# A change to a kernel

A Trainium2 kernel in raw Bass. Each change is traced through the code before it is run; then its result is given, and at the end why.

## The inputs

From the reference program:

~~~python
kernel_name = 'mk_seq_postln_d1_jaxref_r4_b9ac87'
~~~

The reference program's inputs, by name, type and shape:

~~~text
L0_attn_x: float32 [4, 1024, 256]
L0_attn_Wq: float32 [256, 256]
L0_attn_Wk: float32 [256, 256]
L0_attn_Wv: float32 [256, 512]
L0_attn_Wg: float32 [256, 512]
L0_attn_gk_w1: float32 [256, 16]
L0_attn_gk_w2: float32 [16, 256]
L0_attn_gk_b: float32 [256]
L0_attn_Wo: float32 [512, 256]
L0_attn_rms_w: float32 [128]
L0_ffn_w1_w: float32 [1024, 256]
L0_ffn_w1_s: float32 [1024]
L0_ffn_w2_w: float32 [1024, 256]
L0_ffn_w2_s: float32 [1024]
L0_ffn_h1_w: float32 [1024, 1024]
L0_ffn_h1_s: float32 [1024]
L0_ffn_h2_w: float32 [1024, 1024]
L0_ffn_h2_s: float32 [1024]
L0_ffn_w3_w: float32 [256, 1024]
L0_ffn_w3_s: float32 [256]
~~~

## The kernel

This version passes the check below. Parts that the changes do not touch are left out, as marked.

~~~python
import numpy as np
import concourse.bass as bass
from concourse import mybir
from contextlib import ExitStack
F32 = mybir.dt.float32
F32R = mybir.dt.float32r
I32 = mybir.dt.int32
ALU = mybir.AluOpType
ACT = mybir.ActivationFunctionType
AX = mybir.AxisListType.X
P = 128
B, T, D = 4, 1024, 256
H, HK, HV = 4, 64, 128
LR = 16
DV = H * HV
C = 128
NT = T // C
TOK = B * C
KC = D // P
HP = H // 2
G = HP * B
LEVELS = 7
HID = 1024
MC = HID // P
EPS = 1e-5
GATE_NORM = 16.0
NQ = HP * 8
NL = HP * 7
NG = 15
N123 = 2 * KC * HID + MC * D
NH = MC * HID
LOOKS = 4
NCHECK = NT * LOOKS
CW = (N123 + 2 * NH) // NCHECK
def level_masks():
    m = np.zeros((P, LEVELS, 64), np.float32)
    for l in range(LEVELS):
        s = 1 << l
        for col in range(64):
            block = col // s
            m[2 * s * block:2 * s * block + s, l, col] = 1.0
    return m
def build(nc, x, xT, w_attn, w_o, gk1, gk2, gk_b, rms_w, w123, wh1, wh2, s_in, w3_s, consts, level_mask, out):
    ctx = ExitStack()
    with ctx:
        def sem(name):
            return ctx.enter_context(nc.semaphore(name))
        def sb_in(scope):
            return lambda name, shape, dt=F32: scope.enter_context(nc.sbuf_tensor(name, shape, dt))
        sb = sb_in(ctx)
        ps = ctx.enter_context(nc.psum_tensor("ps", [P, 8, 512], F32))
        bank_g = [0, 1, 2]
        bank_x = 3
        bank_o = [4, 5]
# ... lines 55 to 57 left out
        def x1_tile(t):
            return x1[:, bass.ds(t * (B * D), B * D)]
        def x1_row(t, b):
            return x1[:, bass.ds(t * (B * D) + b * D, D)]
# ... lines 62 to 66 left out
        flag_i = sb("flag_i", [P, 1], I32)
# ... lines 68 to 77 left out
        rrms = small[:, 96:112]
        flag_p = small[:, 112:113]
        flag_f = small[:, 113:114]
        unequal = small[:, 120:120 + NCHECK]
# ... lines 82 to 111 left out
        rounded = a_("rounded", [P, CW], F32R)
        stage = a_("stage", [P, 2, CW])
        wo_hi = a_("wo_hi", [P, H, D], F32R)
        wo_lo = a_("wo_lo", [P, H, D], F32R)
        og = a_("og", [P, B, DV])
# ... lines 117 to 124 left out
        def total(l):
            n = C >> l
            if l == 0:
                return decay[:, :, :]
            flat = tot[:, :, :].rearrange("p g c -> p (g c)")
            return flat[:, tot_at[l]:tot_at[l] + G * n].rearrange("p (g n) -> p g n", g=G)
# ... lines 131 to 147 left out
        dw = nc.dram_tensor("dw", [P, N123 + 2 * NH], F32, kind="Internal").ap()
        consts_in = sem("consts_in")
        gates_in = sem("gates_in")
        wqk_in = sem("wqk_in")
        wrest_in = sem("wrest_in")
        copied = sem("copied")
        w123_in = sem("w123_in")
        wh1_in = sem("wh1_in")
        wh2_in = sem("wh2_in")
        stage_in = [sem("stage_in0"), sem("stage_in1")]
        rounded_done = sem("rounded_done")
        checked = sem("checked")
        flag_done = sem("flag_done")
# ... lines 161 to 191 left out
        og_ready = sem("og_ready")
# ... lines 193 to 201 left out
        rrms_done = sem("rrms_done")
# ... lines 203 to 205 left out
        flag_local = sem("flag_local")
        flag_all = sem("flag_all")
# ... lines 208 to 228 left out
        def wait_alone(eng, semaphore, value):
            eng.wait_ge(semaphore, value)
            eng.sem_inc(passed[eng.engine], 1)
        def g_vg(t, j):
            return t * NG + (7 + j)
        def g_next(t, j):
            return t * NG + (15 + j)
        @block.sync
        def _(sp):
# ... lines 238 to 246 left out
            sp.dma_start(rms[:], rms_w.partition_broadcast(P)).then_inc(consts_in, 16)
            sp.dma_start(w3s[:], w3_s.partition_broadcast(P)).then_inc(consts_in, 16)
            sp.dma_start(scales[:], s_in).then_inc(consts_in, 16)
            sp.dma_start(dw[:, 0:N123], w123).then_inc(copied, 16)
            sp.dma_start(dw[:, N123:N123 + NH], wh1).then_inc(copied, 16)
            sp.dma_start(dw[:, N123 + NH:], wh2).then_inc(copied, 16)
            sp.wait_ge(copied, 48)
            sp.dma_start(w123r[:].bitcast(F32), dw[:, 0:N123]).then_inc(w123_in, 16)
            def stage_piece(t, i, free=True):
                if free:
                    sp.wait_ge(checked, t * LOOKS + i - 1)
                sp.dma_start(stage[:, i % 2, :], dw[:, bass.ds(t * LOOKS * CW + i * CW, CW)]).then_inc(stage_in[i % 2], 16)
            def tile_loads(t, more_x=True, first=False):
                stage_piece(t, 0, free=not first)
                stage_piece(t, 1, free=not first)
                if more_x:
                    sp.wait_ge(x_split, t + 1)
                    sp.dma_start(xs[:], xT[bass.ds(t + 1, 1)].rearrange("o p c n -> (o p) c n")).then_inc(x_in, 16)
                if not first:
                    sp.wait_ge(y_out, t * B)
                sp.dma_start(xtok[:], x[:, bass.ds(t * C, C), :].rearrange("b p d -> p b d")).then_inc(xtok_in, 16)
                stage_piece(t, 2)
                stage_piece(t, 3)
            tile_loads(0, first=True)
            with sp.Fori(1, NT - 1) as t:
                tile_loads(t)
            tile_loads(NT - 1, more_x=False)
            sp.wait_ge(g_done, g_vg(NT - 1, 8))
            sp.wait_ge(lev_out, NT * NL)
            sp.dma_start(wh1r[:].bitcast(F32), dw[:, N123:N123 + NH].rearrange("p (c n) -> p c n", c=MC)).then_inc(wh1_in, 16)
            sp.wait_ge(o_done, NT * B)
            sp.dma_start(wh2r[:].bitcast(F32), dw[:, N123 + NH:].rearrange("p (c n) -> p c n", c=MC)).then_inc(wh2_in, 16)
            with sp.Fori(0, NT) as t:
                sp.wait_ge(y2_ready, t + 1)
# ... lines 281 to 284 left out
        def _(pe):
            def split_product(dst, pairs):
                n = 3 * len(pairs)
                i = 0
                for w_hi, w_lo, x_h, x_l in pairs:
                    for a, b in ((w_hi, x_h), (w_hi, x_l), (w_lo, x_h)):
                        last = nc.tensor.matmul(dst, a, b, start=i == 0, stop=i == n - 1)
                        i += 1
                return last
            def feature_group(n, j, t_is_first=False):
                if not (t_is_first and j < 3):
                    pe.wait_ge(g_out, n - 2)
# ... lines 297 to 310 left out
                last.then_inc(g_done, 1)
            def token_group(t, j):
                pe.wait_ge(g_out, g_vg(t, j) - 2)
                b = j % B
                off = 2 * D if j < B else 4 * D
                last = split_product(ps[:, bank_g[(7 + j) % 3], :], [
                    (x_hi[:, c, b * C:(b + 1) * C], x_lo[:, c, b * C:(b + 1) * C],
                     wa_hi[:, c, off:off + DV], wa_lo[:, c, off:off + DV]) for c in range(KC)])
                last.then_inc(g_done, 1)
            def level(t, l, first=False):
                s = 1 << l
                for hp in range(HP):
                    pe.wait_ge(q_ready, t * NQ + HP * l + hp + 1)
                    if l == 0:
                        pe.wait_ge(g_out, t * NG + 7)
                        if not first:
                            pe.wait_ge(st_out, t * B - 1 + hp)
                    else:
                        pe.wait_ge(k_ready, t * NL + HP * (l - 1) + hp + 1)
                        pe.wait_ge(lev_out, t * NL + HP * (l - 1) + hp + 1)
                    for b in range(B):
                        g = hp * B + b
                        right = q2[:, g, :, :].rearrange("p h (n s) -> p h n s", s=2 * s)[:, :, :, s:2 * s]
                        last = nc.tensor.matmul(ps[:, bank_s[hp], b * C:(b + 1) * C], k[:, g, :], right,
                                                start=True, stop=True)
                    last.then_inc(lev_done, 1)
            def diag(t):
                pe.wait_ge(qk_ready, t + 1)
                for g in range(G):
                    last = nc.tensor.matmul(ps[:, bank_x, 2 * g:2 * g + 2], qk[:, g, :], select,
                                            start=True, stop=True)
                last.then_inc(diag_done, 1)
            def transpose_o(t, b):
                if b == 0:
                    pe.wait_ge(diag_out, t + 2)
                else:
                    pe.wait_ge(ogt_lo_out, t * B + b)
                pe.wait_ge(og_ready, t * B + b + 1)
                for h in range(H):
                    last = nc.tensor.transpose(ps[:, bank_x, h * P:(h + 1) * P],
                                               og[:, b, h * P:(h + 1) * P], ident)
                last.then_inc(ogt_done, 1)
            def project_o(t, b):
                pe.wait_ge(ogt_lo_out, t * B + b + 1)
                if b >= 2:
                    pe.wait_ge(y_out, t * B + b - 1)
                split_product(ps[:, bank_o[b % 2], 0:D], [
                    (ogt_hi[:, h, :], ogt_lo[:, h, :], wo_hi[:, h, :], wo_lo[:, h, :])
                    for h in range(H)]).then_inc(wo_done, 1)
# ... lines 360 to 397 left out
            def transpose_x1(src):
                for c in range(KC):
                    for b in range(B):
                        last = nc.tensor.transpose(ps[:, 6 + c, b * C:(b + 1) * C], src(b, c), ident)
                    last.then_inc(tp_done, 1)
            def tile(t, first=False, last=False):
                if first:
                    pe.wait_ge(w_split, 2)
                    pe.wait_ge(consts_in, 5 * 16)
                token_group(t, 0)
                level(t, 0, first)
                diag(t)
                level(t, 1)
                if not first:
                    transpose_o(t - 1, 0)
                token_group(t, 1)
                for b in range(3):
                    level(t, 2 + b)
                    if not first:
                        project_o(t - 1, b)
                        transpose_o(t - 1, b + 1)
                    token_group(t, 2 + b)
                level(t, 5)
                if not first:
                    project_o(t - 1, 3)
                token_group(t, 5)
                level(t, 6)
                token_group(t, 6)
                token_group(t, 7)
                if last:
                    pe.wait_ge(lev_out, NT * NL)
                    transpose_x1(lambda b, c: x1[:, b * D + c * P:b * D + (c + 1) * P])
                    for b in range(B):
                        attend(t, b, first)
                    return
                transpose_k(t)
                nxt = lambda j: feature_group(g_next(t, j), j)
                attend(t, 0, first)
                pe.wait_ge(x_split, t + 2)
                nxt(0)
                new_state(t, 0)
                attend(t, 1, first)
                nxt(1)
                nxt(2)
                new_state(t, 1)
                attend(t, 2, first)
                nxt(3)
                new_state(t, 2)
                attend(t, 3, first)
                nxt(4)
                new_state(t, 3)
                nxt(5)
                nxt(6)
# ... lines 451 to 463 left out
            def ffn(exact):
# ... lines 465 to 474 left out
                def last_heads(b):
                    pe.wait_ge(og_ready, (NT - 1) * B + b + 1)
                    if b == 0:
                        pe.wait_ge(o_out, NT * B)
# ... lines 479 to 484 left out
                def last_project(b):
                    pe.wait_ge(ogt_lo_out, (NT - 1) * B + b + 1)
                    if b:
                        pe.wait_ge(y_out, (NT - 1) * B + b)
                    split_product(ps[:, bank_o[1], 0:D], [
                        (ogt_hi[:, h, :], ogt_lo[:, h, :], wo_hi[:, h, :], wo_lo[:, h, :])
                        for h in range(H)]).then_inc(wo_done, 1)
                def ffn_tile(t, first=False, last=False):
                    for m in range(MC):
                        if m >= 3:
                            pe.wait_ge(ha_ready, t * MC + m - 2)
                        elif first and m == 0:
                            pe.wait_ge(g_out, NT * NG)
                            pe.wait_ge(diag_out, NT)
                            pe.wait_ge(ogt_lo_out, (NT - 1) * B)
                        elif m < 2 and not first:
                            pe.wait_ge(gelu_done, t * 2 * MC - 2 + 2 * m)
                        def ready(c):
                            if m == 0:
                                pe.wait_ge(tp_lo, t * KC + c + 1)
                        bank = pair_1[m % 3]
                        product(ps[:, bank, :], w1r, x1t_hi, x1t_lo, m, ready)
                        product(ps[:, bank + 1, :], w2r, x1t_hi, x1t_lo, m,
                                lambda c: None).then_inc(f1_done, 1)
                        if first and 2 <= m < 6:
                            last_project(m - 2)
                        if first and 1 <= m < 5:
                            last_heads(m - 1)
                    if first:
                        pe.wait_ge(wh1_in, 16)
                    for m in range(MC):
                        if m < 4:
                            pe.wait_ge(ha_ready, t * MC + MC - 1 + m // 2)
                        else:
                            pe.wait_ge(gelu_done, t * 2 * MC + m - 3)
                        def ready(c):
                            if m == 0:
                                pe.wait_ge(lo_ready, t * 3 * MC + c + 1)
                        product(ps[:, m % 4, :], wh1r, ha_hi, ha_lo, m, ready).then_inc(f23_done, 1)
                    if first:
                        pe.wait_ge(wh2_in, 16)
                    for m in range(MC):
                        pe.wait_ge(gelu_done, t * 2 * MC + MC + m - 3)
                        def ready(c):
                            if m == 0:
                                pe.wait_ge(lo_ready, t * 3 * MC + MC + c + 1)
                        product(ps[:, m % 4, :], wh2r, hb_hi, hb_lo, m, ready).then_inc(f23_done, 1)
                    if not last:
                        pe.wait_ge(xcur_ready, t + 1)
                        transpose_x1(lambda b, c: xcur[:, b, c * P:(c + 1) * P])
                    if first:
                        pe.wait_ge(y_out, NT * B)
                    for b in range(B):
                        if not (first and b < 2):
                            pe.wait_ge(f4_out, t * B + b - 1)
                        i = 0
                        for c in range(MC):
                            if b == 0:
                                pe.wait_ge(lo_ready, t * 3 * MC + 2 * MC + c + 1)
                            for half in (ha_hi, ha_lo):
                                mm = nc.tensor.matmul(
                                    ps[:, 4 + b % 2, 0:D], as_is(half[:, c, b * C:(b + 1) * C]),
                                    as_is(w3r[:, c, :]), start=i == 0, stop=i == 2 * MC - 1)
                                i += 1
                        mm.then_inc(f4_done, 1)
# ... lines 550 to 553 left out
            pe.wait_ge(w123_in, 16)
            pe.wait_ge(flag_done, 1)
            odd_weights = pe.value_load(flag_i[0:1, 0:1], min_val=0, max_val=1)
            with pe.If(odd_weights == 0):
# ... lines 558 to 561 left out
        def _(act):
            chain = [0]
            def evacuate(n, j, dst, func, **kw):
                act.wait_ge(g_done, n + 1)
                nc.scalar.activation(dst, ps[0:dst.shape[0], bank_g[j % 3], :], func, **kw).then_inc(g_out, 1)
            def half(hp):
                return slice(hp * B, (hp + 1) * B)
            def feature_out(n, j, t=None):
                if j == 0:
                    if t is not None:
                        act.wait_ge(x1_done, t)
                    evacuate(n, j, r_sb, ACT.Copy)
                elif j < 3:
                    evacuate(n, j, gl[:, half(j - 1), :].rearrange("p b c -> p (b c)"), ACT.Identity,
                             bias=gkb_sb[:, j - 1:j])
                elif j < 5:
                    evacuate(n, j, q[:, half(j - 3), :].rearrange("p b c -> p (b c)"), ACT.Copy,
                             scale=HK ** -0.5)
                else:
                    evacuate(n, j, k[:, half(j - 5), :].rearrange("p b c -> p (b c)"), ACT.Copy)
            def softplus(t, n, first=False):
                act.preload_act_table_set("natural_log_exp_and_others")
                act.wait_ge(g_out, n)
                if not first:
                    act.wait_ge(diag_done, t)
                nc.scalar.activation(ex[:], gl[:], ACT.Abs).then_inc(act_chain, 1)
                act.wait_ge(act_chain, t * 2 + 1)
                nc.scalar.activation(ex[:], ex[:], ACT.Exp, scale=-1.0).then_inc(act_chain, 1)
                act.wait_ge(act_chain, t * 2 + 2)
                nc.scalar.activation(ex[:], ex[:], ACT.Ln, bias=1.0).then_inc(ln_g, 1)
            def decays(t):
                act.wait_ge(neg_g, t + 1)
                nc.scalar.activation(decay[:], ex[:], ACT.Exp, scale=1.0 / GATE_NORM).then_inc(decay_ready, 1)
            def hi_o(t, b):
                act.wait_ge(ogt_done, t * B + b + 1)
                nc.scalar.activation(ogt_hi[:].rearrange("p h c -> p (h c)"), ps[:, bank_x, :],
                                     ACT.Copy).then_inc(ogt_hi_out, 1)
            def v_out(t, b):
                evacuate(g_vg(t, b), 7 + b, v[:, b, :], ACT.Copy)
            def gate_out(t, b):
                evacuate(g_vg(t, 4 + b), 11 + b, gate[:, b, :], ACT.Silu)
            def square(t, b):
                act.wait_ge(o_done, t * B + b + 1)
                if b:
                    act.wait_ge(o_out, t * B + b)
                nc.scalar.activation(sq[:], ps[:, bank_o[b % 2], :], ACT.Square).then_inc(sq_done, 1)
            def x1_hi(t):
                for c in range(KC):
                    act.wait_ge(tp_done, t * KC + c + 1)
                    nc.scalar.activation(x1t_hi[:, c, :], ps[:, 6 + c, :], ACT.Copy).then_inc(tp_hi, 1)
            def root_heads(t):
                act.wait_ge(rms_in, t + 1)
                nc.scalar.activation(sroot, smean, ACT.Sqrt).then_inc(rms_root, 1)
            def tile(t, first=False, last=False):
                v_out(t, 0)
                if not first:
                    root_heads(t - 1)
                    hi_o(t - 1, 0)
                for b in range(1, 4):
                    v_out(t, b)
                    if not first:
                        hi_o(t - 1, b)
                for b in range(4):
                    gate_out(t, b)
                if not first:
                    act.wait_ge(ln_in, t)
                    nc.scalar.activation(sdev, vare, ACT.Sqrt).then_inc(ln_root, 1)
                if last:
                    x1_hi(0)
                    for b in range(B):
                        square(t, b)
                    return
                for hp in range(HP):
                    act.wait_ge(kt_done, t * HP + hp + 1)
                    nc.scalar.activation(kt[:, half(hp), :].rearrange("p b c -> p (b c)"),
                                         ps[:, bank_s[hp], :], ACT.Copy).then_inc(kt_out, 1)
                nxt = lambda j: feature_out(g_next(t, j), j, None if first else t)
                square(t, 0)
                nxt(0)
                square(t, 1)
                nxt(1)
                nxt(2)
                softplus(t + 1, g_next(t, 3))
                square(t, 2)
                nxt(3)
                decays(t + 1)
                square(t, 3)
                nxt(4)
                nxt(5)
                nxt(6)
            act.wait_ge(gates_in, 3 * 16)
            for j in range(3):
                feature_out(j, j)
            softplus(0, 3, first=True)
            for j in range(3, 7):
                feature_out(j, j)
# ... lines 658 to 662 left out
            def hi_part(t, m):
                act.wait_ge(ha_ready, t * MC + m + 1)
                nc.scalar.activation(ha_hi[:, m, :], hf[:, m % 2, :], ACT.Copy).then_inc(hi1_ready, 1)
            def gelu(t, layer, m):
                j = layer * MC + m
                act.wait_ge(f23_done, t * 2 * MC + (j - MC) + 1)
                act.wait_ge(lo_ready, t * 3 * MC + j - 1)
                nc.scalar.activation(hf[:, m % 2, :], ps[:, m % 4, :], ACT.Gelu,
                                     scale=scales[:, layer + 1, m:m + 1]).then_inc(gelu_done, 1)
            def last_heads_hi(b):
                act.wait_ge(ogt_done, (NT - 1) * B + b + 1)
                nc.scalar.activation(ogt_hi[:].rearrange("p h c -> p (h c)"), ps[:, bank_o[0], :],
                                     ACT.Copy).then_inc(ogt_hi_out, 1)
            def root_y2(n):
                act.wait_ge(ln2_in, n)
                nc.scalar.activation(sdev, vare, ACT.Sqrt).then_inc(ln2_root, 1)
            def ffn_tile(t, first=False, last=False):
                for m in range(MC):
                    act.wait_ge(f1_done, t * MC + m + 1)
                    if not (first and m < 2):
                        act.wait_ge(ha_ready, t * MC + m - 1)
                    nc.scalar.activation(sil[:, m % 2, :], ps[:, pair_1[m % 3], :], ACT.Silu,
                                         scale=scales[:, 0, m:m + 1]).then_inc(sil_done, 1)
                    if m:
                        hi_part(t, m - 1)
                    if first and 2 <= m < 6:
                        last_heads_hi(m - 2)
                hi_part(t, MC - 1)
                if first:
                    act.wait_ge(ln_in, NT)
                    nc.scalar.activation(sdev, vare, ACT.Sqrt).then_inc(ln_root, 1)
                else:
                    root_y2(t)
                for m in range(MC):
                    gelu(t, 1, m)
                for m in range(MC):
                    gelu(t, 2, m)
                if not last:
                    x1_hi(t + 1)
# ... lines 702 to 708 left out
        def _(dve):
            def split_x(t):
                dve.wait_ge(x_in, t * 16 + 16)
                nc.vector.tensor_copy(x_hi[:], xs[:]).then_inc(xh_done, 1)
                dve.wait_ge(xh_done, t + 1)
                nc.vector.tensor_tensor(x_lo[:], xs[:], x_hi[:].bitcast(F32), ALU.subtract).then_inc(x_split, 1)
            def start_q(t, hp, n_q):
# ... lines 716 to 721 left out
                op.then_inc(q_ready, 1)
            def level(t, l, first=False):
                s = 1 << l
                n = C // (2 * s)
                for hp in range(HP):
                    gs = slice(hp * B, (hp + 1) * B)
                    dve.wait_ge(lev_done, t * NL + HP * l + hp + 1)
                    dve.wait_ge(q_ready, t * NQ + HP * l + hp + 1)
                    if l or hp or not first:
                        dve.wait_ge(lev_out, t * NL + HP * l + hp)
                    if l == 1:
                        dve.wait_ge(diag_out, t + 1)
                    if l:
                        dve.wait_ge(tot_ready, t * LEVELS + l)
                    for par in range(2):
                        rows = slice(par * HK, (par + 1) * HK)
                        left = total(l)[rows, gs].rearrange("p g (n two) -> p g n two", two=2)[:, :, :, 0:1]
                        right = q2[rows, gs, par, :].rearrange("p g (n s) -> p g n s", s=2 * s)[:, :, :, s:2 * s]
                        op = nc.vector.tensor_tensor(right, right, left.to_broadcast([HK, B, n, s]), ALU.mult)
                    op.then_inc(q_ready, 1)
                    dst = att[:, gs, :, :].rearrange("p g h (n s) -> p (g h) n s", s=2 * s)[:, :, :, s:2 * s]
                    src = ps[:, bank_s[hp], :].rearrange("p (g n s) -> p g n s", n=n, s=s)
                    msk = masks[:, l, :].bitcast(I32).rearrange("p (o n s) -> p o n s", o=1, s=s)
                    nc.vector.copy_predicated(dst, msk.to_broadcast([P, 2 * B, n, s]), src).then_inc(lev_out, 1)
            def diagonal(t):
                dve.wait_ge(lev_out, t * NL + HP)
                wait_alone(dve, diag_done, t + 1)
                src = ps[:, bank_x, 0:2 * G].rearrange("p (g o) -> p g o", o=1)
                msk = ident.bitcast(I32).rearrange("p (o c) -> p o c", o=1)
                nc.vector.copy_predicated(att[:].rearrange("p g h c -> p (g h) c"),
                                          msk.to_broadcast([P, 2 * G, C]),
                                          src.to_broadcast([P, 2 * G, C])).then_inc(diag_out, 1)
            def normed_heads(t):
                dve.wait_ge(rms_root, t + 1)
                nc.vector.reciprocal(rrms, sroot).then_inc(rrms_done, 1)
                dve.wait_ge(rrms_done, t + 1)
                for b in range(B):
                    o_h = og[:, b, :].rearrange("p (h n) -> p h n", h=H)
                    sc = rrms[:, b * H:(b + 1) * H].rearrange("p (h o) -> p h o", o=1)
                    nc.vector.tensor_tensor(o_h, o_h, sc.to_broadcast([P, H, HV]), ALU.mult).then_inc(og_ready, 1)
            def lo_o(t, b):
                dve.wait_ge(ogt_hi_out, t * B + b + 1)
                nc.vector.tensor_tensor(ogt_lo[:].rearrange("p h c -> p (h c)"), ps[:, bank_x, :],
                                        ogt_hi[:].bitcast(F32).rearrange("p h c -> p (h c)"),
                                        ALU.subtract).then_inc(ogt_lo_out, 1)
            def residual(t, b, bank=None):
                if b == 0:
                    dve.wait_ge(xtok_in, t * 16 + 16)
                dve.wait_ge(wo_done, t * B + b + 1)
                bank = bank_o[b % 2] if bank is None else bank
                nc.vector.tensor_tensor(y[:, b, :], ps[:, bank, 0:D], xtok[:, b, :],
                                        ALU.add).then_inc(y_out, 1)
                dve.wait_ge(y_out, t * B + b + 1)
                nc.vector.bn_stats(stats[:, b, :], y[:, b, :]).then_inc(st_stats, 1)
                wait_alone(dve, st_stats, t * B + b + 1)
                nc.vector.bn_aggr(mv[:, b, :], stats[:, b, :]).then_inc(st_aggr, 1)
            def var_eps(n_aggr, done):
                dve.wait_ge(st_aggr, n_aggr)
                nc.vector.tensor_scalar(vare, mv[:, :, 1:2].rearrange("p b o -> p (b o)"), EPS, None,
                                        ALU.add).then_inc(done, 1)
            def norm_rows(src, dst, n_root, root, last_sem, n_rstd):
                dve.wait_ge(root, n_root)
                nc.vector.reciprocal(rstd, sdev).then_inc(rstd_done, 1)
                dve.wait_ge(rstd_done, n_rstd)
                for b in range(B):
                    op = nc.vector.tensor_scalar(dst(b), src(b), mv[:, b, 0:1], rstd[:, b:b + 1],
                                                 ALU.subtract, ALU.mult)
                op.then_inc(last_sem, 1)
            def finish_x1(t):
                norm_rows(lambda b: y[:, b, :], lambda b: x1_row(t, b), t + 1, ln_root, x1_done, t + 1)
            def neg_gate(t):
                dve.wait_ge(ln_g, t + 1)
                nc.vector.scalar_tensor_tensor(ex[:], gl[:], 0.0, ex[:], ALU.min, ALU.subtract).then_inc(neg_g, 1)
            def heads_out(t, b):
                dve.wait_ge(gw_ready, t * B + b + 1)
                dve.wait_ge(sq_done, t * B + b + 1)
                nc.vector.tensor_tensor(og[:, b, :], ps[:, bank_o[b % 2], :], gate[:, b, :], ALU.mult)
                nc.vector.tensor_reduce(ssum[:, b * H:(b + 1) * H], sq[:].rearrange("p (h n) -> p h n", h=H),
                                        AX, ALU.add).then_inc(o_out, 1)
            def state_out(t, b):
                dve.wait_ge(st_done, t * B + b + 1)
# ... lines 803 to 813 left out
            def head_means(t):
                dve.wait_ge(o_out, t * B + B)
                nc.vector.tensor_scalar(smean, ssum, 1.0 / HV, EPS, ALU.mult, ALU.add).then_inc(rms_in, 1)
            def x1_lo(t):
                for c in range(KC):
                    dve.wait_ge(tp_hi, t * KC + c + 1)
                    nc.vector.tensor_tensor(x1t_lo[:, c, :], ps[:, 6 + c, :], x1t_hi[:, c, :].bitcast(F32),
                                            ALU.subtract).then_inc(tp_lo, 1)
            def look(t, i):
                dve.wait_ge(rounded_done, t * LOOKS + i + 1)
                nc.vector.scalar_tensor_tensor(rounded[:].bitcast(F32), stage[:, i % 2, :], 1.0,
                                               rounded[:].bitcast(F32), ALU.mult, ALU.not_equal,
                                               accum_out=unequal[:, bass.ds(t * LOOKS + i, 1)]).then_inc(checked, 1)
            def tile(t, first=False, last=False):
                level(t, 0, first)
                if not first:
                    normed_heads(t - 1)
                diagonal(t)
                level(t, 1)
                if not first:
                    lo_o(t - 1, 0)
                for b in range(3):
                    level(t, 2 + b)
                    if not first:
                        residual(t - 1, b)
                        lo_o(t - 1, b + 1)
                level(t, 5)
                look(t, 0)
                if not first:
                    residual(t - 1, 3)
                    var_eps(t * B, ln_in)
                level(t, 6)
                if not last:
                    dve.wait_ge(g_done, g_vg(t, 8))
                    split_x(t + 1)
                if not first:
                    finish_x1(t - 1)
                if last:
                    x1_lo(0)
                    for b in range(B):
                        heads_out(t, b)
                        if b + 1 < LOOKS:
                            look(t, b + 1)
                    head_means(t)
                    return
                heads_out(t, 0)
                state_out(t, 0)
                look(t, 1)
                heads_out(t, 1)
                state_out(t, 1)
                neg_gate(t + 1)
                look(t, 2)
                heads_out(t, 2)
                state_out(t, 2)
                dve.wait_ge(o_done, t * B + B)
                start_q(t + 1, 0, g_next(t, 4))
                state_out(t, 3)
                start_q(t + 1, 1, g_next(t, 5))
                heads_out(t, 3)
                head_means(t)
                look(t, 3)
# ... lines 875 to 897 left out
            tile(0, first=True)
            with dve.Fori(1, NT - 1) as t:
                tile(t)
            tile(NT - 1, last=True)
            dve.wait_ge(checked, NCHECK)
            nc.vector.tensor_reduce(flag_p, unequal, AX, ALU.max).then_inc(flag_local, 1)
            dve.wait_ge(flag_all, 1)
            nc.vector.tensor_scalar(flag_i[:], flag_f, 0.0, None, ALU.is_gt).then_inc(flag_done, 1)
            def lo_part(t, layer, m):
                dst = (ha_lo, hb_lo, ha_lo)[layer]
                hi = (ha_hi, hb_hi, ha_hi)[layer]
                if layer == 0:
                    dve.wait_ge(hi1_ready, t * MC + m + 1)
                else:
                    n = t * 2 * MC + (layer - 1) * MC + m + 1
                    dve.wait_ge(gelu_done, n)
                    nc.vector.tensor_copy(hi[:, m, :], hf[:, m % 2, :]).then_inc(hi23_ready, 1)
                    dve.wait_ge(hi23_ready, n)
                nc.vector.tensor_tensor(dst[:, m, :], hf[:, m % 2, :], hi[:, m, :].bitcast(F32),
                                        ALU.subtract).then_inc(lo_ready, 1)
            def last_heads_lo(b):
                dve.wait_ge(ogt_hi_out, (NT - 1) * B + b + 1)
                nc.vector.tensor_tensor(ogt_lo[:].rearrange("p h c -> p (h c)"), ps[:, bank_o[0], :],
                                        ogt_hi[:].bitcast(F32).rearrange("p h c -> p (h c)"),
                                        ALU.subtract).then_inc(ogt_lo_out, 1)
            def norm_y2(t):
                norm_rows(lambda b: xcur[:, b, :], lambda b: x1_row(t, b), t + 1, ln2_root, y2_ready, t + (NT + 1))
            def ffn_tile(t, first=False, last=False):
                for m in range(MC):
                    dve.wait_ge(sil_done, t * MC + m + 1)
                    if m >= 2 or not first:
                        dve.wait_ge(lo_ready, t * 3 * MC + m - 1)
                    nc.vector.scalar_tensor_tensor(hf[:, m % 2, :], ps[:, pair_1[m % 3] + 1, :],
                                                   scales[:, 1, m:m + 1], sil[:, m % 2, :], ALU.mult,
                                                   ALU.mult).then_inc(ha_ready, 1)
                    if m:
                        lo_part(t, 0, m - 1)
                    if first and m == 0:
                        normed_heads(NT - 1)
                    if first and 3 <= m < 7:
                        residual(NT - 1, m - 3, bank_o[1])
                    if first and 2 <= m < 6:
                        last_heads_lo(m - 2)
                lo_part(t, 0, MC - 1)
                if first:
                    var_eps(NT * B, ln_in)
                    finish_x1(NT - 1)
                    dve.wait_ge(x1_done, NT)
                else:
                    norm_y2(t - 1)
                for layer in (1, 2):
                    for m in range(MC):
                        lo_part(t, layer, m)
                if not last:
                    x1_lo(t + 1)
                for b in range(B):
                    dve.wait_ge(f4_done, t * B + b + 1)
                    nc.vector.tensor_tensor(xcur[:, b, :], ps[:, 4 + b % 2, 0:D], w3s[:], ALU.mult).then_inc(f4_out, 1)
                    dve.wait_ge(f4_out, t * B + b + 1)
                    nc.vector.tensor_tensor(xcur[:, b, :], xcur[:, b, :], x1_row(t, b), ALU.add).then_inc(res2, 1)
                    dve.wait_ge(res2, t * B + b + 1)
                    nc.vector.bn_stats(stats[:, b, :], xcur[:, b, :]).then_inc(st_stats, 1)
                    wait_alone(dve, st_stats, t * B + (NT * B + b + 1))
                    nc.vector.bn_aggr(mv[:, b, :], stats[:, b, :]).then_inc(st_aggr, 1)
                var_eps(t * B + (NT * B + B), ln2_in)
# ... lines 963 to 968 left out
        def _(pool):
            nc.gpsimd.memset(gk1_hi[:].bitcast(F32), 0.0)
            nc.gpsimd.memset(gk1_lo[:].bitcast(F32), 0.0).then_inc(zeroed, 1)
            nc.gpsimd.memset(q2[:], 0.0).then_inc(zeroed, 1)
            nc.gpsimd.memset(att[:], 0.0).then_inc(zeroed, 1)
            nc.gpsimd.memset(state[:], 0.0).then_inc(zeroed, 1)
            pool.wait_ge(consts_in, 5 * 16)
            def totals(t, l):
                if l == 1:
                    pool.wait_ge(decay_ready, t + 1)
                else:
                    pool.wait_ge(tot_ready, t * LEVELS + (l - 1))
                pairs = total(l - 1).rearrange("p g (n two) -> p g n two", two=2)
                dst = total(l).rearrange("p g (n o) -> p g n o", o=1)
                nc.gpsimd.tensor_tensor(dst, pairs[:, :, :, 0:1], pairs[:, :, :, 1:2],
                                        ALU.mult).then_inc(tot_ready, 1)
            def level(t, l):
                s = 1 << l
                n = C // (2 * s)
                right = total(l).rearrange("p g (n two) -> p g n two", two=2)[:, :, :, 1:2]
                left = k[:].rearrange("p g (n s) -> p g n s", s=2 * s)[:, :, :, 0:s]
                for hp in range(HP):
                    gs = slice(hp * B, (hp + 1) * B)
                    pool.wait_ge(lev_done, t * NL + HP * l + hp + 1)
                    if l:
                        pool.wait_ge(k_ready, t * NL + HP * (l - 1) + hp + 1)
                        pool.wait_ge(tot_ready, t * LEVELS + l)
                    else:
                        pool.wait_ge(qk_ready, t + 1)
                    nc.gpsimd.tensor_tensor(left[:, gs], left[:, gs], right[:, gs].to_broadcast([P, B, n, s]),
                                            ALU.mult).then_inc(k_ready, 1)
            def round_piece(t, i, free=True):
                wait_alone(pool, stage_in[i % 2], t * (LOOKS // 2 * 16) + (i // 2 + 1) * 16)
                if free:
                    wait_alone(pool, checked, t * LOOKS + i)
                nc.gpsimd.tensor_copy(rounded[:], stage[:, i % 2, :]).then_inc(rounded_done, 1)
            def tile(t, first=False, last=False):
                totals(t, 1)
                pool.wait_ge(g_out, t * NG + 7)
                pool.wait_ge(decay_ready, t + 1)
                nc.gpsimd.tensor_tensor(qk[:], q[:], k[:], ALU.mult).then_inc(qk_ready, 1)
                for l in range(LEVELS - last):
                    level(t, l)
                    if l + 2 <= LEVELS - last:
                        totals(t, l + 2)
                    if l == 4:
                        round_piece(t, 0, free=not first)
                for b in range(B):
                    pool.wait_ge(g_out, g_vg(t, 4 + b) + 1)
                    g_h = gate[:, b, :].rearrange("p (h n) -> p h n", h=H)
                    w_h = rms[:].rearrange("p (o n) -> p o n", o=1)
                    nc.gpsimd.tensor_tensor(g_h, g_h, w_h.to_broadcast([P, H, HV]), ALU.mult).then_inc(gw_ready, 1)
                for i in range(1, LOOKS):
                    round_piece(t, i)
            tile(0, first=True)
            with pool.Fori(1, NT - 1) as t:
                tile(t)
            tile(NT - 1, last=True)
            pool.wait_ge(flag_local, 1)
            nc.gpsimd.partition_all_reduce(flag_f, flag_p, P, bass.bass_isa.ReduceOp.max).then_inc(flag_all, 1)
            def copy_x1(t):
                nc.gpsimd.tensor_copy(xcur[:].rearrange("p b d -> p (b d)"), x1_tile(t)).then_inc(xcur_ready, 1)
            wait_alone(pool, x1_done, 2)
            copy_x1(1)
            with pool.Fori(2, NT) as t:
                wait_alone(pool, y2_ready, t - 1)
                copy_x1(t)
_OUTS = [((B, T, D), "float32")]
def kernel(**inputs):
# ... lines 1038 to 1040 left out
    def rows(w, chunks):
        return w.reshape(chunks, P, -1).transpose(1, 0, 2)
# ... lines 1043 to 1069 left out
    for name, v in sent.items():
        v = np.ascontiguousarray(v)
        arrays[f"in_{name}"] = v
        args.append(nc.dram_tensor(f"in_{name}", v.shape, mybir.dt.from_np(v.dtype), kind="ExternalInput").ap())
    for i, (shape, dtype) in enumerate(_OUTS):
        args.append(nc.dram_tensor(f"out_{i}", shape, mybir.dt.from_np(np.dtype(dtype)), kind="ExternalOutput").ap())
# ... lines 1076 to 1079 left out
~~~

## The check

Each version is built for the chip and then run in the instruction-level simulator with its race detector on. The run must end, and the outputs must be finite and agree with the reference within bounds. A version can fail by a data race, a semaphore race, a deadlock, NaN or inf, wrong values, a read of memory that it has not written, or a refusal by the build. The simulator fills memory that was never written with NaN and refuses most reads of bytes that still belong to an earlier tile.

## Change 1, to the kernel above

~~~diff
--- before.py
+++ after.py
@@ -150,7 +150,8 @@
         gates_in = sem("gates_in")
         wqk_in = sem("wqk_in")
         wrest_in = sem("wrest_in")
-        copied = sem("copied")
+        w123_copied = sem("w123_copied")
+        wh_copied = sem("wh_copied")
         w123_in = sem("w123_in")
         wh1_in = sem("wh1_in")
         wh2_in = sem("wh2_in")
@@ -247,11 +248,11 @@
             sp.dma_start(rms[:], rms_w.partition_broadcast(P)).then_inc(consts_in, 16)
             sp.dma_start(w3s[:], w3_s.partition_broadcast(P)).then_inc(consts_in, 16)
             sp.dma_start(scales[:], s_in).then_inc(consts_in, 16)
-            sp.dma_start(dw[:, 0:N123], w123).then_inc(copied, 16)
-            sp.dma_start(dw[:, N123:N123 + NH], wh1).then_inc(copied, 16)
-            sp.dma_start(dw[:, N123 + NH:], wh2).then_inc(copied, 16)
-            sp.wait_ge(copied, 48)
+            sp.dma_start(dw[:, 0:N123], w123).then_inc(w123_copied, 16)
+            sp.wait_ge(w123_copied, 16)
             sp.dma_start(w123r[:].bitcast(F32), dw[:, 0:N123]).then_inc(w123_in, 16)
+            sp.dma_start(dw[:, N123:N123 + NH], wh1).then_inc(wh_copied, 16)
+            sp.dma_start(dw[:, N123 + NH:], wh2).then_inc(wh_copied, 16)
             def stage_piece(t, i, free=True):
                 if free:
                     sp.wait_ge(checked, t * LOOKS + i - 1)
@@ -262,12 +263,17 @@
                 if more_x:
                     sp.wait_ge(x_split, t + 1)
                     sp.dma_start(xs[:], xT[bass.ds(t + 1, 1)].rearrange("o p c n -> (o p) c n")).then_inc(x_in, 16)
+                else:
+                    stage_piece(t, 2)
+                    stage_piece(t, 3)
                 if not first:
                     sp.wait_ge(y_out, t * B)
                 sp.dma_start(xtok[:], x[:, bass.ds(t * C, C), :].rearrange("b p d -> p b d")).then_inc(xtok_in, 16)
-                stage_piece(t, 2)
-                stage_piece(t, 3)
+                if more_x:
+                    stage_piece(t, 2)
+                    stage_piece(t, 3)
             tile_loads(0, first=True)
+            sp.wait_ge(wh_copied, 32)
             with sp.Fori(1, NT - 1) as t:
                 tile_loads(t)
             tile_loads(NT - 1, more_x=False)
@@ -407,16 +413,18 @@
                 token_group(t, 0)
                 level(t, 0, first)
                 diag(t)
+                token_group(t, 1)
                 level(t, 1)
                 if not first:
                     transpose_o(t - 1, 0)
-                token_group(t, 1)
+                token_group(t, 2)
                 for b in range(3):
                     level(t, 2 + b)
                     if not first:
                         project_o(t - 1, b)
                         transpose_o(t - 1, b + 1)
-                    token_group(t, 2 + b)
+                    if b < 2:
+                        token_group(t, 3 + b)
                 level(t, 5)
                 if not first:
                     project_o(t - 1, 3)
@@ -612,16 +620,39 @@
             def root_heads(t):
                 act.wait_ge(rms_in, t + 1)
                 nc.scalar.activation(sroot, smean, ACT.Sqrt).then_inc(rms_root, 1)
+            def normed_heads(t):
+                act.wait_ge(rrms_done, t + 1)
+                for b in range(B):
+                    for h in range(H):
+                        o_h = og[:, b, h * HV:(h + 1) * HV]
+                        op = nc.scalar.activation(o_h, o_h, ACT.Copy, scale=rrms[:, b * H + h:b * H + h + 1])
+                    op.then_inc(og_ready, 1)
+            def round_piece(t, i, first=False):
+                act.wait_ge(stage_in[i % 2], t * (LOOKS // 2 * 16) + (i // 2 + 1) * 16)
+                if not first:
+                    act.wait_ge(checked, t * LOOKS + i)
+                nc.scalar.activation(rounded[:], stage[:, i % 2, :], ACT.Copy).then_inc(rounded_done, 1)
             def tile(t, first=False, last=False):
                 v_out(t, 0)
                 if not first:
                     root_heads(t - 1)
+                    normed_heads(t - 1)
+                v_out(t, 1)
+                if last:
+                    round_piece(t, 0)
+                if not first:
                     hi_o(t - 1, 0)
+                v_out(t, 2)
                 for b in range(1, 4):
-                    v_out(t, b)
                     if not first:
                         hi_o(t - 1, b)
-                for b in range(4):
+                    if b < 3:
+                        (v_out if b == 1 else gate_out)(t, 3 if b == 1 else 0)
+                    if last:
+                        round_piece(t, b)
+                if not last:
+                    round_piece(t, 0, first)
+                for b in range(1, 4):
                     gate_out(t, b)
                 if not first:
                     act.wait_ge(ln_in, t)
@@ -638,10 +669,12 @@
                 nxt = lambda j: feature_out(g_next(t, j), j, None if first else t)
                 square(t, 0)
                 nxt(0)
+                round_piece(t, 1)
                 square(t, 1)
                 nxt(1)
                 nxt(2)
                 softplus(t + 1, g_next(t, 3))
+                round_piece(t, 2)
                 square(t, 2)
                 nxt(3)
                 decays(t + 1)
@@ -649,6 +682,7 @@
                 nxt(4)
                 nxt(5)
                 nxt(6)
+                round_piece(t, 3)
             act.wait_ge(gates_in, 3 * 16)
             for j in range(3):
                 feature_out(j, j)
@@ -678,6 +712,8 @@
                 nc.scalar.activation(sdev, vare, ACT.Sqrt).then_inc(ln2_root, 1)
             def ffn_tile(t, first=False, last=False):
                 for m in range(MC):
+                    if first and 2 <= m < 6:
+                        last_heads_hi(m - 2)
                     act.wait_ge(f1_done, t * MC + m + 1)
                     if not (first and m < 2):
                         act.wait_ge(ha_ready, t * MC + m - 1)
@@ -685,8 +721,6 @@
                                          scale=scales[:, 0, m:m + 1]).then_inc(sil_done, 1)
                     if m:
                         hi_part(t, m - 1)
-                    if first and 2 <= m < 6:
-                        last_heads_hi(m - 2)
                 hi_part(t, MC - 1)
                 if first:
                     act.wait_ge(ln_in, NT)
@@ -751,9 +785,10 @@
                 nc.vector.copy_predicated(att[:].rearrange("p g h c -> p (g h) c"),
                                           msk.to_broadcast([P, 2 * G, C]),
                                           src.to_broadcast([P, 2 * G, C])).then_inc(diag_out, 1)
-            def normed_heads(t):
+            def inverse_roots(t):
                 dve.wait_ge(rms_root, t + 1)
                 nc.vector.reciprocal(rrms, sroot).then_inc(rrms_done, 1)
+            def normed_heads(t):
                 dve.wait_ge(rrms_done, t + 1)
                 for b in range(B):
                     o_h = og[:, b, :].rearrange("p (h n) -> p h n", h=H)
@@ -819,17 +854,24 @@
                     dve.wait_ge(tp_hi, t * KC + c + 1)
                     nc.vector.tensor_tensor(x1t_lo[:, c, :], ps[:, 6 + c, :], x1t_hi[:, c, :].bitcast(F32),
                                             ALU.subtract).then_inc(tp_lo, 1)
+            def flag():
+                dve.wait_ge(checked, NCHECK)
+                nc.vector.tensor_reduce(flag_p, unequal, AX, ALU.max).then_inc(flag_local, 1)
+                dve.wait_ge(flag_all, 1)
+                nc.vector.tensor_scalar(flag_i[:], flag_f, 0.0, None, ALU.is_gt).then_inc(flag_done, 1)
             def look(t, i):
                 dve.wait_ge(rounded_done, t * LOOKS + i + 1)
                 nc.vector.scalar_tensor_tensor(rounded[:].bitcast(F32), stage[:, i % 2, :], 1.0,
                                                rounded[:].bitcast(F32), ALU.mult, ALU.not_equal,
                                                accum_out=unequal[:, bass.ds(t * LOOKS + i, 1)]).then_inc(checked, 1)
             def tile(t, first=False, last=False):
+                if not first:
+                    inverse_roots(t - 1)
                 level(t, 0, first)
-                if not first:
-                    normed_heads(t - 1)
                 diagonal(t)
                 level(t, 1)
+                if last:
+                    look(t, 0)
                 if not first:
                     lo_o(t - 1, 0)
                 for b in range(3):
@@ -837,13 +879,18 @@
                     if not first:
                         residual(t - 1, b)
                         lo_o(t - 1, b + 1)
+                    if last:
+                        look(t, b + 1)
                 level(t, 5)
-                look(t, 0)
+                if not last:
+                    look(t, 0)
                 if not first:
                     residual(t - 1, 3)
                     var_eps(t * B, ln_in)
                 level(t, 6)
-                if not last:
+                if last:
+                    flag()
+                else:
                     dve.wait_ge(g_done, g_vg(t, 8))
                     split_x(t + 1)
                 if not first:
@@ -852,8 +899,6 @@
                     x1_lo(0)
                     for b in range(B):
                         heads_out(t, b)
-                        if b + 1 < LOOKS:
-                            look(t, b + 1)
                     head_means(t)
                     return
                 heads_out(t, 0)
@@ -899,10 +944,6 @@
             with dve.Fori(1, NT - 1) as t:
                 tile(t)
             tile(NT - 1, last=True)
-            dve.wait_ge(checked, NCHECK)
-            nc.vector.tensor_reduce(flag_p, unequal, AX, ALU.max).then_inc(flag_local, 1)
-            dve.wait_ge(flag_all, 1)
-            nc.vector.tensor_scalar(flag_i[:], flag_f, 0.0, None, ALU.is_gt).then_inc(flag_done, 1)
             def lo_part(t, layer, m):
                 dst = (ha_lo, hb_lo, ha_lo)[layer]
                 hi = (ha_hi, hb_hi, ha_hi)[layer]
@@ -924,6 +965,10 @@
                 norm_rows(lambda b: xcur[:, b, :], lambda b: x1_row(t, b), t + 1, ln2_root, y2_ready, t + (NT + 1))
             def ffn_tile(t, first=False, last=False):
                 for m in range(MC):
+                    if first and 3 <= m < 7:
+                        residual(NT - 1, m - 3, bank_o[1])
+                    if first and 2 <= m < 6:
+                        last_heads_lo(m - 2)
                     dve.wait_ge(sil_done, t * MC + m + 1)
                     if m >= 2 or not first:
                         dve.wait_ge(lo_ready, t * 3 * MC + m - 1)
@@ -933,11 +978,8 @@
                     if m:
                         lo_part(t, 0, m - 1)
                     if first and m == 0:
+                        inverse_roots(NT - 1)
                         normed_heads(NT - 1)
-                    if first and 3 <= m < 7:
-                        residual(NT - 1, m - 3, bank_o[1])
-                    if first and 2 <= m < 6:
-                        last_heads_lo(m - 2)
                 lo_part(t, 0, MC - 1)
                 if first:
                     var_eps(NT * B, ln_in)
@@ -997,12 +1039,7 @@
                         pool.wait_ge(qk_ready, t + 1)
                     nc.gpsimd.tensor_tensor(left[:, gs], left[:, gs], right[:, gs].to_broadcast([P, B, n, s]),
                                             ALU.mult).then_inc(k_ready, 1)
-            def round_piece(t, i, free=True):
-                wait_alone(pool, stage_in[i % 2], t * (LOOKS // 2 * 16) + (i // 2 + 1) * 16)
-                if free:
-                    wait_alone(pool, checked, t * LOOKS + i)
-                nc.gpsimd.tensor_copy(rounded[:], stage[:, i % 2, :]).then_inc(rounded_done, 1)
-            def tile(t, first=False, last=False):
+            def tile(t, last=False):
                 totals(t, 1)
                 pool.wait_ge(g_out, t * NG + 7)
                 pool.wait_ge(decay_ready, t + 1)
@@ -1011,21 +1048,17 @@
                     level(t, l)
                     if l + 2 <= LEVELS - last:
                         totals(t, l + 2)
-                    if l == 4:
-                        round_piece(t, 0, free=not first)
+                if last:
+                    pool.wait_ge(flag_local, 1)
+                    nc.gpsimd.partition_all_reduce(flag_f, flag_p, P, bass.bass_isa.ReduceOp.max).then_inc(flag_all, 1)
                 for b in range(B):
                     pool.wait_ge(g_out, g_vg(t, 4 + b) + 1)
                     g_h = gate[:, b, :].rearrange("p (h n) -> p h n", h=H)
                     w_h = rms[:].rearrange("p (o n) -> p o n", o=1)
                     nc.gpsimd.tensor_tensor(g_h, g_h, w_h.to_broadcast([P, H, HV]), ALU.mult).then_inc(gw_ready, 1)
-                for i in range(1, LOOKS):
-                    round_piece(t, i)
-            tile(0, first=True)
-            with pool.Fori(1, NT - 1) as t:
+            with pool.Fori(0, NT - 1) as t:
                 tile(t)
             tile(NT - 1, last=True)
-            pool.wait_ge(flag_local, 1)
-            nc.gpsimd.partition_all_reduce(flag_f, flag_p, P, bass.bass_isa.ReduceOp.max).then_inc(flag_all, 1)
             def copy_x1(t):
                 nc.gpsimd.tensor_copy(xcur[:].rearrange("p b d -> p (b d)"), x1_tile(t)).then_inc(xcur_ready, 1)
             wait_alone(pool, x1_done, 2)
~~~

### Trace

1. Hunks in order.
 - `copied` becomes `w123_copied` and `wh_copied`.
 - SP issues the wh copies after the w123r load and waits for them before tile 1.
 - The last tile loads `stage` pieces 2 and 3 before the `y_out` wait.
 - PE moves token groups 1 to 4 one place earlier.
 - ACT gains `normed_heads` (`og`, `rrms`, `og_ready`) and `round_piece` (`rounded`, `rounded_done`). `gate_out(t,0)` moves up.
 - ACT `last_heads_hi` moves before the f1 wait.
 - DVE splits off `inverse_roots`. In the last tile it looks earlier and calls `flag()` after level 6. `residual` and `last_heads_lo` move up in the FFN.
 - Pool loses rounding, loops from 0, and does the all-reduce before the gate products.

2. DRAM copies. N123 = 4096+2048 = 6144, NH = 8192, and CW = 22528/32 = 704. Tile 0 reads columns 0 to 2815, all below 6144 and covered by `w123_copied` 16. Tile 2 reads 5632 to 8447. `sp.wait_ge(wh_copied, 32)` before tile 1 requires both DMAs in full, since 32 is the whole sum. The wh1r and wh2r loads come later on SP, so every reader is behind a wait.

3. Stage slots. Piece 2 reuses slot 0 after `checked >= 4t+1`, which is look(t,0). Piece 3 waits for 4t+2. ACT waits for `stage_in[i%2]` at 32t+16 for i=0,1 and at 32t+32 for i=2,3. For t=7 these are 240 and 256. Could a later DMA fill an earlier count? Its issue needs the look that follows the earlier landing, so two transfers never share a semaphore in flight. That satisfies the warning on the Trainium skill's DMA page.

4. `rounded`. ACT writes piece i after `checked >= 4t+i`, and DVE looks after `rounded_done >= 4t+i+1`. For t=0, i=0 nothing is prior. An ACT Copy into F32R is already used for `x1t_hi`, and fp32 stage input in SBUF is legal.

5. Middle-tile cycle, t=3. ACT runs square 0, nxt 0, round 1, square 1, nxt 1 and 2, softplus, round 2. Round 1 needs look 0, which DVE does after level 5. DVE look 1 needs round 1, which needs feature group 0, and PE gates that on `x_split` 5. DVE raises that count before `heads_out`. Round 2 needs look 1 (checked 14), and `neg_gate` precedes look 2 while softplus precedes round 2. Round 3 needs look 2 (15). The printed chain descends without a cycle. attend, new_state and state_out are partly left out.

6. Last tile, t=7. ACT has v0, roots, normed, v1, round 0, hi 0, v2, hi 1, v3, round 1, hi 2, gate 0, round 2, hi 3, round 3. DVE has level 1, look 0, lo 0, then level 2, residual 0, lo 1, look 1, and so on. Round 1 waits on look 0, and look 1 follows lo 1, whose hi 1 is before round 1. v3 waits on token group 3, which PE issues after transpose 1. Round 3 waits for 31 looks, meaning look 2 at b=1. SP pieces 2 and 3 no longer sit behind `y_out` 28, which residual 3 raises after look 3; left behind it, they would have hung. The moved lines close this.

7. Token groups. Group j waits `g_out >= g_vg-2`, which frees bank `(7+j)%3` after three groups. ACT evacuates in numerical order 7 to 14. For t=0, b=1 gives v3 and b=2 gives gate 0, then gates 1 to 3, so the numbering agrees with PE order. Does gate 0 overwrite a gate still being read? ACT has already passed `rms_in`, raised after all the earlier `heads_out`.

8. ACT `normed_heads(t-1)`. It waits `rrms_done` t, raised by `inverse_roots(t-1)`. That needs `rms_root` t, issued by ACT after v0, and v0 needs only PE's first token group. Is `og` from `heads_out` complete, since its multiply has no increment? The DVE reduce after it increments `o_out`, `head_means` waits for that, and `rms_in` carries it. The skill's PSUM page gives VectorE and ScalarE queues as strict FIFO. The scale `rrms[:, n:n+1]` is a [P,1] fp32 operand. `og_ready` rises four per tile, 28 from ACT. DVE's four come only after lo_o(6,3), itself behind PE's wait for 28, so both producers are ordered. The next `heads_out` write follows PE's transposes through `ogt_done`, hi and lo.

9. Flag. DVE waits for 32 looks, reduces, then waits on Pool. Pool reaches `flag_local` after levels 0 to 5. DVE level 6 needs totals 1 to 6, all issued by l=4. Pool's gate products follow the reduce, and DVE needs them only after `flag()`. There is no cycle. Pool's tile has no first-only wait left, so `Fori(0, NT-1)` gives the same counts.

10. FFN moves. PE: last_heads(0) at m=1; last_project(0) and last_heads(1) at m=2. ACT hi(0) and DVE lo(0) start m=2. Residual 0 starts DVE m=3 and feeds last_project(1)'s `y_out` 29 at PE m=3. PE m=6 needs `ha_ready` 4. These descend. Part of last_heads is left out.

11. The earlier flag also weakens an order. Previously `flag_done` followed every last-tile `heads_out`. Could PE write a PSUM bank still read? The FFN waits `g_out` 120, `diag_out` 8, `ogt_lo_out` 28 and `tp_lo`, and last_heads waits `o_out` 32. Could ACT's `sil` overwrite something DVE reads? The printed FFN has no root_heads(7), yet DVE m=0 waits `rms_root` 8. So that call must precede ACT's FFN tile, and it waits `rms_in` 8 after all heads.

12. Pool's `copy_x1(1)` was behind `flag_local` at the end of DVE's last tile. It now follows `x1_done` 2 and the gate products, so it may run during attend(7,·). Does `xcur` share bytes with an attention buffer? Its allocation is left out, so no collision can be shown. `x1` row 1 itself is complete by `x1_done` 2.

13. Weighing: every printed count and chain closes. The riskiest new access shown is ACT's in-place `og` scaling, closed by `act.wait_ge(rrms_done, t + 1)` and the o_out/rms_in chain. The residual risk is a data race through the unseen placement of `xcur`, now written earlier. The forecast is a pass, with a race the main alternative.

Verdict before the run: it passes the check (chance of passing: 66 in 100).

### Result

The version passed the check.

## Why change 1 passed

A near version deadlocked:

~~~text
DeadlockException: Deadlock detected!
simulate(): machine quiescent with 6 timeline(s) still parked — deadlock:
  Core 0: SP waits for DVE, DVE waits for ACT, ACT waits for SP.
  The program has branches, so an instruction said to be still to come may never run.
  Core 0: SP is stuck at I-139 (DMACopy, kernel.py:268): y_out (Sem150) is 26 and must be >= 28. DVE I-5750 (TensorTensor, kernel.py:803) would add 1, but comes 11 instructions after I-5734, where DVE is stuck; 5 more instructions would add to it.
[cut]
~~~

From that version to this one:

~~~diff
--- before.py
+++ after.py
@@ -264,9 +264,13 @@
                     sp.wait_ge(x_split, t + 1)
                     sp.dma_start(xs[:], xT[bass.ds(t + 1, 1)].rearrange("o p c n -> (o p) c n")).then_inc(x_in, 16)
+                else:
+                    stage_piece(t, 2)
+                    stage_piece(t, 3)
                 if not first:
                     sp.wait_ge(y_out, t * B)
                 sp.dma_start(xtok[:], x[:, bass.ds(t * C, C), :].rearrange("b p d -> p b d")).then_inc(xtok_in, 16)
-                stage_piece(t, 2)
-                stage_piece(t, 3)
+                if more_x:
+                    stage_piece(t, 2)
+                    stage_piece(t, 3)
             tile_loads(0, first=True)
             sp.wait_ge(wh_copied, 32)
~~~

The riskiest spot is the last tile, t=7, where looks now sit between the residuals. DVE runs `residual(6,1)`, `lo_o(6,2)`, `look(7,2)`, level 4, then `residual(6,2)`. `look(7,2)` needs `rounded_done` 31, from ACT's `round_piece(7,2)`. That needs `stage_in[0]` at 256, the load of piece 2.

In the near version SP issued that load after `sp.wait_ge(y_out, t * B)`, so behind `y_out` 28. The message gives `y_out` 26, so `residual(6,0)` and `residual(6,1)` had run and the next increment had not. It also gives the ring SP, DVE, ACT, SP. The message is cut, so DVE's stuck instruction is likely `look(7,2)` and ACT's `round_piece(7,2)`; those are the only printed waits that fit the ring.

The `else:` branch places `stage_piece(t, 2)` and `stage_piece(t, 3)` before the `y_out` wait. They then need only `checked` 29 and 30, which are looks 0 and 1. Both looks precede `residual(6,2)`, so the chain descends. Middle tiles keep the old order safely, because there looks 1 to 3 follow residual 3.

The deciding rule comes from the code: an engine's stream must not hold a load behind a wait whose increments come after that load's own consumer.

The trace in hindsight. The forecast was right. Step 6 decided it: it named pieces 2 and 3, the `y_out` 28 wait and the hang that the old place would give, which the near run showed. Step 10 rested partly on left-out `last_heads` and `product`, step 5 on `attend`, `new_state` and `state_out`. Step 11 inferred that a left-out `root_heads(7)` precedes ACT's FFN tile, and step 12 left the placement of `xcur` open. The pass shows no race reported there in the simulator; the allocation itself remains unprinted and a chip run was not run.

To carry over. When a consumer of loaded data is moved ahead of work that raises some semaphore, check the loading queue for a wait on that same semaphore placed before the load, in the peeled last tile separately from the loop.
